# A change to a kernel

A Trainium2 kernel in raw Bass. Each change is traced through the code before it is run; then its result is given, and at the end why.

## The inputs

From the reference program:

~~~python
kernel_name = 'mk_flamingo_gated_d2_seqx_r8_60c9e1'
~~~

The reference program's inputs, by name, type and shape:

~~~text
x: float32 [8, 128, 512]
ctx_4096: float32 [8, 128, 512]
mask_SxS2_bk0: bool [128, 128]
g_xattn: float32 [2]
g_ffn: float32 [2]
L0_xattn_Wq: float32 [512, 4096]
L0_xattn_Wk: float32 [512, 512]
L0_xattn_Wv: float32 [512, 512]
L0_xattn_Wo: float32 [4096, 512]
L0_ffn_gate_w: float32 [512, 8]
L0_ffn_up_w: float32 [512, 1024]
L0_ffn_down_w: float32 [1024, 512]
L0_ffn_fc1_w: float32 [512, 256]
L0_ffn_fc2_w: float32 [256, 512]
L0_ffn_expert_w: float32 [256, 256]
L0_ffn_ln_gamma: float32 [512]
L0_ffn_ln_beta: float32 [512]
L1_xattn_w_q: float32 [512, 512]
L1_xattn_w_k: float32 [128, 512]
L1_xattn_w_v: float32 [128, 512]
L1_xattn_w_out: float32 [512, 512]
L1_ffn_gate_w: float32 [8, 512]
L1_ffn_gate_b: float32 [8]
L1_ffn_expert_w: float32 [8, 512, 512]
L1_ffn_expert_b: float32 [8, 512]
~~~

## The kernel

This version passes the check below. Parts that the changes do not touch are left out, as marked.

~~~python
from contextlib import ExitStack
import concourse.bass as bass
from concourse import mybir
ALU = mybir.AluOpType
ACT = mybir.ActivationFunctionType
F32 = mybir.dt.float32
F32R = mybir.dt.float32r
U8 = mybir.dt.uint8
U32 = mybir.dt.uint32
I32 = mybir.dt.int32
AX_X = mybir.AxisListType.X
P = 128
B = 8
D = 512
KT = D // P
HALF = 4
LN_EPS = 1e-5
KVH = 4
GROUP = 8
QUAD = 4
NQUAD = KVH * GROUP // QUAD
STEPS = NQUAD * B
KEYS = 2 * P
# ... lines 24 to 27 left out
HT1 = P // D1
M1 = H1 // HT1
SHARE1 = H1 // G1
UNITS1 = B * G1
SCALE1 = float(D1) ** -0.5
MASKED = -3.0e38
NE = 8
TILES = B + NE - 1
CHOICE = 6
INT = 1024
LAT = 256
IT = INT // P
LT = LAT // P
def program(nc, x, ctxT, mask, g_xattn, g_ffn, Wq, Wk, Wv, Wo, gate0, up_w, down_w, fc1_w, fc2_w,
            latent_w, ln_gamma, ln_beta, wqT, wkT, wvT, woutT, gate1T, gate1_b, expertT, expert_b, out):
    ctx = ExitStack()
    with ctx:
        def sb(name, shape, dt=F32):
            return ctx.enter_context(nc.sbuf_tensor(name, shape, dt))
        def sem(name):
            return ctx.enter_context(nc.semaphore(name))
        PS = ctx.enter_context(nc.psum_tensor("PS", [P, 8, 512], F32))
        bank = [PS[:, k, :] for k in range(8)]
        X = sb("X", [P, B, D])
# ... lines 52 to 93 left out
        END = (NE + 1) * 4096
        arena = sb("arena", [P, END], F32R)
        arena_end = sb("arena_end", [P, 1024 + P + 2 * KT * NE], F32R)
        late = sb("late", [P, 2048])
        def region(at, words):
            return arena[:, at:at + words] if at < END else arena_end[:, at - END:at - END + words]
        HT = region(0, 8192).rearrange("p (s k t) -> p s k t", s=2, k=KT)
        RA, RB, RC, RD, RE = 8192, 16384, 24576, 32768, 37888
        Wk_r = region(RB, 4096).rearrange("p (s k n) -> p s k n", s=2, k=KT)
        Wv_r = region(RB + 4096, 4096).rearrange("p (s k n) -> p s k n", s=2, k=KT)
        CT = region(RC, 8192).rearrange("p (s k t) -> p s k t", s=2, k=KT)
        wk1_r = region(RA + 4096, 1024).rearrange("p (s k n) -> p s k n", s=2, k=KT)
        wv1_r = region(RA + 5120, 1024).rearrange("p (s k n) -> p s k n", s=2, k=KT)
        stage = region(RD, 4096).rearrange("p (j s n) -> p j s n", j=4, s=2)
        Wq_r = region(RA, 8192).rearrange("p (j s k n) -> p j s k n", j=2, s=2, k=KT)
        Wo_r = region(RB, 8192).rearrange("p (j s h n) -> p j s h n", j=2, s=2, h=QUAD)
        qT = region(RC, 8192).rearrange("p (j s h t) -> p j s h t", j=2, s=2, h=QUAD)
        Kb = region(RD, 1024).rearrange("p (j s t) -> p j s t", j=2, s=2)
        Vb = region(RD + 1024, 1024).rearrange("p (j s k n) -> p j s k n", j=2, s=2, k=2)
        PT = region(RD + 2048, 2048).rearrange("p (s k n) -> p s k n", s=2, k=2)
        OT = region(RD + 4096, 1024).rearrange("p (s n) -> p s n", s=2)
        up_r = region(RA, 8192).rearrange("p (s k n) -> p s k n", s=2, k=KT)
        down_r = region(RB, 8192).rearrange("p (s k n) -> p s k n", s=2, k=IT)
        actT = region(RC, 8192).rearrange("p (s k t) -> p s k t", s=2, k=IT)
        xlT = region(RC, 2048).rearrange("p (s k t) -> p s k t", s=2, k=LT)
# ... lines 119 to 124 left out
        KB = region(RB, 8192).rearrange("p (m s h t) -> p m s h t", m=M1, s=2, h=HT1)
        qT1 = region(RC, 8192).rearrange("p (f s m t) -> p f s m t", f=2, s=2, m=M1)
        OT1 = region(RD, 2048).rearrange("p (j s k t) -> p j s k t", j=2, s=2, k=KT)
        maskr = region(RD + 2048, 512)
# ... lines 129 to 132 left out
        XST = region(0, 2048).rearrange("p (j s k t) -> p j s k t", j=2, s=2, k=KT)
        ys = late.rearrange("p (j n) -> p j n", j=4)
        onehT = region(2048, B * P)[0:NE, :]
        ebias_r = region(RD + 4096, 1024).rearrange("p (s n) -> p s n", s=2)[0:NE]
        zeros = region(RD + 4096, 512).bitcast(F32)
        ebias = V1.rearrange("p b g d -> p (b g d)")[0:NE, 0:D]
        table = late[:, 1024:1536]
        before = table[:, 0:P]
        ones = table[:, P:2 * P]
        starts = table[:, 256:264]
        earlier = table[:, 264:328].rearrange("p (e f) -> p e f", e=NE)
        iota_tiles = table[:, 328:328 + TILES]
        tiles_of = table[:, 416:424]
        first_of = table[:, 424:432]
        slotf = table[:, 432:440]
        blockf = table[:, 440:440 + TILES]
        routing = late[:, 1536:1536 + P]
        gwords = 2 * KT * NE
        gw = region(RE, gwords).rearrange("p (s k n) -> p s k n", s=2, k=KT)
        identr = region(RE + gwords, P)
        def gate_wide(k):
            at = [RE + part * KT * NE + k * NE for part in range(2)]
            return region(at[0], P), region(at[1], P)
        Kscr = nc.dram_tensor("Kscr", [KVH, B, P, 2, KEYS], F32).ap()
        Vscr = nc.dram_tensor("Vscr", [KVH, B, P, 2, 2, P], F32).ap()
        Xscr = nc.dram_tensor("Xscr", [TILES * P, D], F32).ap()
        Yscr = nc.dram_tensor("Yscr", [TILES * P, D], F32).ap()
# ... lines 160 to 205 left out
        eb_loaded = sem("eb_loaded")
        eb_hi = sem("eb_hi")
# ... lines 208 to 227 left out
        mask_made = sem("mask_made")
        kb_zero = sem("kb_zero")
        kb_loaded = [sem(f"kb_loaded{m}") for m in range(M1)]
        q1_mm = sem("q1_mm")
        q1_hi = sem("q1_hi")
# ... lines 233 to 246 left out
        y1_acc = sem("y1_acc")
        tables_made = sem("tables_made")
        xscr_zero = sem("xscr_zero")
        ex_lo = sem("ex_lo")
        g1_rank = sem("g1_rank")
# ... lines 252 to 272 left out
        def kv_jobs(part):
            out = []
            for half in range(2):
                out += [("K", part, h, half) for h in range(KVH)]
                out += [("V", part, half * HALF + b) for b in range(HALF)]
            return out
        JOBS = kv_jobs(0) + [("k1", 0), ("k1", 1), ("v1", 0), ("v1", 1), ("v1t", 0), ("v1t", 1)] + kv_jobs(1)
        HAS_LO = [j[0] in ("K", "V", "k1") for j in JOBS]
        LOS = [sum(HAS_LO[:n + 1]) for n in range(len(JOBS))]
        STORE = [sum(j[0] in "KV" for j in JOBS[:n]) for n in range(len(JOBS))]
        NCTX = 16
        NA = 16
        C_WQ0 = 2
        C_WO0 = C_WQ0 + KT
        C_STEP = C_WO0 + QUAD
        C_UP = C_STEP + STEPS - B
        C_FC = C_UP + 8
        C_DOWN = C_FC + 5
        C_WQ1 = C_DOWN + IT
        C_WOUT = C_WQ1 + KT
        C_EX = C_WOUT + KT
        C_POOL = C_EX + 7 * KT
        C_ALL = C_EX + NE * KT
        ORDER = [6, 5, 7, 2, 1, 3, 4, 0]
# ... lines 297 to 309 left out
        def raw_as(c, parts):
            return raw[:, c % 4, :].rearrange("p (k n) -> p k n", k=parts)
        def mlp_chunk(c):
# ... lines 313 to 323 left out
            if c < C_WQ1:
                k = c - C_DOWN
                return down_v[:, k, :], down_r[:, 0, k, :], down_r[:, 1, k, :], raw[:, c % 4, :]
            if c < C_WOUT:
                k = c - C_WQ1
                return wq1_v[:, k, :], wq1_r[:, 0, k, :], wq1_r[:, 1, k, :], raw[:, c % 4, :]
            k = c - C_WOUT
            return wout_v[:, k, :], wout_r[:, 0, k, :], wout_r[:, 1, k, :], raw[:, c % 4, :]
        def first_chunk(a):
            k, kind = a % 4, a // 4
            if a < 2 * KT:
                k, kind = a // 2, a % 2
            if kind == 0:
                return Wk_v[:, k, :], Wk_r[:, 0, k, :], Wk_r[:, 1, k, :]
            if kind == 2:
                return Wv_v[:, k, :], Wv_r[:, 0, k, :], Wv_r[:, 1, k, :]
            t = 0 if kind == 1 else 512
            return ctx_v[:, k, t:t + 512], CT[:, 0, k, t:t + 512], CT[:, 1, k, t:t + 512]
        def f32(ap):
            return ap.bitcast(F32)
        def product(pe, acc, w, m, first, last):
            pe.matmul(acc, w[0], m[0], start=first, stop=False)
            pe.matmul(acc, w[0], m[1], start=False, stop=False)
            return pe.matmul(acc, w[1], m[0], start=False, stop=last)
        def contract(pe, acc, pairs):
            for n, (w, m) in enumerate(pairs):
                mm = product(pe, acc, w, m, n == 0, n == len(pairs) - 1)
            return mm
        def hilo(buf, *at):
            return buf[(slice(None), 0) + at], buf[(slice(None), 1) + at]
        def steps_of(eng, step):
            for c in range(B):
                step(0, c)
            with eng.Fori(0, 3) as i:
                for c in range(B, B + 16):
                    step(i, c)
            for c in range(B, B + 10):
                step(3, c)
        def number(i, c):
            return 16 * i + c if isinstance(i, int) else None
        def step_chunk(c):
            k, at = c % B, (c // B + 1) % 2
            return hilo(Wq_r[:, at], k) if k < KT else hilo(Wo_r[:, at], k - KT)
        def lnbank(t):
            return bank[6 + t % 2] if t < 3 * B else bank[7]
        def expert_chunk(c):
            e, k = ORDER[(c - C_EX) // KT], (c - C_EX) % KT
            return ex_v[e, k], Ex[e][:, 0, k, :], Ex[e][:, 1, k, :]
        def expert_block_free(eng, c):
            e, k = ORDER[(c - C_EX) // KT], (c - C_EX) % KT
            if k == 0 and e == 1:
                eng.wait_ge(s1_mm, UNITS1)
            if k == 0 and e == 0:
                eng.wait_ge(y1_mm, B)
        A = slice(None)
        block = ctx.enter_context(nc.Block())
        @block.sync
        def _(sp):
            def load_first(a):
                if a >= 8:
                    sp.wait_ge(a_lo, a - 7)
                sp.dma_start(work[:, a % 8, :], first_chunk(a)[0]).then_inc(a_loaded[a % 8], 16)
            def load_raw(c, src, dst=None):
                if c >= 4:
                    sp.wait_ge(chunk_split, c - 3)
                sp.dma_start(raw[:, c % 4, :] if dst is None else dst, src).then_inc(raw_loaded[c % 4], 16)
            def load_late(c):
                src, _, _, dst = mlp_chunk(c)
                load_raw(c, src, dst)
            def load_x(b):
                sp.dma_start(X[:, b, :], x[b]).then_inc(x_loaded[b], 16)
            for a in range(8):
                load_first(a)
            load_x(0)
            load_x(1)
            for g, src in enumerate((g_xattn, g_ffn)):
                sp.dma_start(graw[:, 2 * g:2 * g + 2], src.rearrange("(a n) -> a n", a=1).broadcast_to([P, 2])
                             ).then_inc(small_loaded, 16)
            sp.dma_start(graww, gate0.rearrange("(k p) n -> p k n", p=P)).then_inc(small_loaded, 16)
            sp.dma_start(gw1[:, :, :], gate1T.rearrange("(k p) n -> p k n", p=P)).then_inc(small_loaded, 16)
            sp.dma_start(gb1[:, :], gate1_b.rearrange("(a n) -> a n", a=1).broadcast_to([P, NE])
                         ).then_inc(small_loaded, 16)
            sp.dma_start(mask8[:, :], mask).then_inc(small_loaded, 16)
            for a in range(8, 12):
                load_first(a)
            for b in range(2, B):
                load_x(b)
            for a in range(12, NA):
                load_first(a)
            load_raw(0, wkT.rearrange("(k p) n -> p k n", p=P), raw_as(0, KT))
            load_raw(1, wvT.rearrange("(k p) n -> p k n", p=P), raw_as(1, KT))
            for k in range(2):
                load_raw(C_WQ0 + k, Wq_v[k, :, 0:512])
            for n, job in enumerate(JOBS):
                if job[0] not in ("K", "V"):
                    continue
                s = STORE[n]
                sp.wait_ge(kv_lo, LOS[n])
                for part in range(2):
                    if job[0] == "K":
                        _, cl, h, half = job
                        dst = Kscr[h, half * HALF:(half + 1) * HALF, :, part, cl * P:(cl + 1) * P].rearrange("b p t -> p b t")
                        src = stage[:, s % 4, part, :].rearrange("p (b t) -> p b t", b=HALF)
                    else:
                        _, cl, b = job
                        dst = Vscr[:, b, :, part, cl, :].rearrange("h p n -> p h n")
                        src = stage[:, s % 4, part, :].rearrange("p (h n) -> p h n", h=KVH)
                    sp.dma_start(dst, f32(src)).then_inc(kv_stored[s % 4], 16)
                if s in (5, 6):
                    load_raw(C_WQ0 + s - 3, Wq_v[s - 3, :, 0:512])
            sp.dma_start(gam, ln_gamma.rearrange("(a n) -> a n", a=1).broadcast_to([P, D])).then_inc(gb_loaded, 16)
            sp.dma_start(bet, ln_beta.rearrange("(a n) -> a n", a=1).broadcast_to([P, D])).then_inc(gb_loaded, 16)
            for k in range(QUAD):
                load_raw(C_WO0 + k, Wo_v[k])
            def load_K(i, c):
                src = Kscr[bass.ds(i + c // 16, 1), c % B].rearrange("a p s t -> (a p) s t")
                sp.dma_start(f32(Kb[:, c % 2]), src).then_inc(k_loaded[c % 2], 16)
            def load_V(i, c):
                src = Vscr[bass.ds(i + c // 16, 1), c % B].rearrange("a p s k n -> (a p) s k n")
                sp.dma_start(f32(Vb[:, c % 2]), src).then_inc(v_loaded[c % 2], 16)
            def load_step_chunk(i, c):
                j1, k = c // B + 1, c % B
                if k < KT:
                    src = Wq_v[k, :, bass.ds(1024 * i + 512 * j1, 512)]
                else:
                    src = Wo_v[bass.ds(8 * i + QUAD * j1 + k - KT, 1)].rearrange("a p n -> (a p) n")
                sp.wait_ge(chunk_split, C_STEP + 16 * i + c - 3)
                sp.dma_start(raw[:, (C_STEP + c) % 4, :], src).then_inc(raw_loaded[(C_STEP + c) % 4], 16)
            for s in range(4):
                sp.wait_ge(kv_stored[s], 16 * 2 * 8)
            load_K(0, 0)
            def step(i, c):
                n = number(i, c)
                if n is None or n < STEPS:
                    if n is None or n >= 2:
                        sp.wait_ge(o_mm, 16 * i + c - 1)
                    load_V(i, c)
                if n is None or n + 1 < STEPS:
                    if n is None or n >= 1:
                        sp.wait_ge(s_mm, 2 * (16 * i + c))
                    load_K(i, c + 1)
                if n is None or n < STEPS - B:
                    load_step_chunk(i, c)
                elif n < STEPS:
                    load_late(C_UP + n - (STEPS - B))
            steps_of(sp, step)
            for c in range(C_UP + 8, C_EX):
                load_late(c)
            def load_expert(c):
                if c - 4 >= C_POOL:
                    sp.wait_ge(ex_lo, c - 3 - C_POOL)
                    sp.dma_start(raw[:, c % 4, :], expert_chunk(c)[0]).then_inc(raw_loaded[c % 4], 16)
                else:
                    load_raw(c, expert_chunk(c)[0])
            sp.wait_ge(kb_zero, 1)
            for u in range(B * M1):
                b, m = u // M1, u % M1
                if u >= M1:
                    sp.wait_ge(s1_mm, 2 * (u - M1) + 2)
                for h in range(HT1):
                    g = (m * HT1 + h) // (H1 // G1)
                    sp.dma_start(f32(KB[D1 * h:D1 * (h + 1), m, :, h, :]), f32(KT1[D1 * g:D1 * (g + 1), :, b * P:(b + 1) * P])
                                 ).then_inc(kb_loaded[m], 16)
                if u % 2 == 0 and u // 2 < TILES:
                    if u == 0:
                        sp.wait_ge(tables_made, 1)
                    sp.dma_start(Xscr[u // 2 * P:(u // 2 + 1) * P], zeros).then_inc(xscr_zero, 16)
                if u in (6, 13, 18, 23, 28):
                    for k in range(KT):
                        load_expert(C_EX + KT * (6, 13, 18, 23, 28).index(u) + k)
            for c in range(C_EX + 5 * KT, C_ALL):
                load_expert(c)
                if c == C_EX + 6 * KT:
                    sp.wait_ge(o1_mm, UNITS1)
                    sp.dma_start(ebias, expert_b).then_inc(eb_loaded, 16)
            def load_tile(j):
                sp.dma_start(xs_raw[:, j % 4, :], Xscr[j * P:(j + 1) * P]).then_inc(xs_loaded[j % 4], 16)
            sp.wait_ge(scattered, 16 * B)
            for j in range(4):
                load_tile(j)
            for j in range(TILES):
                if j + 4 < TILES:
                    sp.wait_ge(xs_T, j + 1)
                    load_tile(j + 4)
                sp.wait_ge(y_copied, j + 1)
                sp.dma_start(Yscr[j * P:(j + 1) * P], ys[:, j % 4, :]).then_inc(y_stored[j % 4], 16)
            for b in range(B):
                sp.wait_ge(e_acc, b + 1)
                sp.dma_start(out[b], X[:, b, :]).then_inc(out_stored, 16)
            sp.wait_ge(out_stored, 16 * B)
        @block.gpsimd
        def _(pool):
            made = [0]
            def link(ins):
                made[0] += 1
                ins.then_inc(consts_made, 1)
                pool.wait_ge(consts_made, made[0])
            link(pool.memset(ident[:, :], 0.0))
            link(pool.affine_select(out=ident[:, :], in_=ident[:, :], compare_op=ALU.not_equal, fill=1.0, base=0,
                                    pattern=[[-1, P]], channel_multiplier=1))
            link(pool.iota(iota8[:, :], pattern=[[1, NE]], base=0, channel_multiplier=0,
                           allow_small_or_imprecise_dtypes=True))
            link(pool.memset(mhalf[:, :], -0.5))
            link(pool.memset(V1[:, :, :, :], 1.0))
            def ln_power(t):
                b = t % B
                pool.wait_ge(ln_stat, t + 1)
                pool.tensor_tensor(rstd[:, b:b + 1], vareps[:, b:b + 1], mhalf[:, :], ALU.pow).then_inc(ln_rstd, 1)
            own = [0]
            def split(src, hi, lo):
                pool.tensor_copy(hi, src).then_inc(chunk_hi, 1)
                own[0] += 1
                pool.wait_ge(chunk_hi, own[0])
                pool.tensor_tensor(lo, src, f32(hi), ALU.subtract).then_inc(chunk_split, 1)
            def split_static(c, src, hi, lo):
                pool.wait_ge(raw_loaded[c % 4], 16 * (c // 4 + 1))
                split(src, hi, lo)
            def late_low(c):
                _, hi, lo, src = mlp_chunk(c)
                pool.wait_ge(late_hi, c - C_UP + 1)
                pool.tensor_tensor(lo, src, f32(hi), ALU.subtract).then_inc(chunk_split, 1)
            for t in range(4):
                ln_power(t)
            split_static(0, raw_as(0, KT), wk1_r[:, 0], wk1_r[:, 1])
            split_static(1, raw_as(1, KT), wv1_r[:, 0], wv1_r[:, 1])
            for t in range(4, B):
                ln_power(t)
            for k in range(KT):
                c = C_WQ0 + k
                split_static(c, raw[:, c % 4, :], Wq_r[:, 0, 0, k, :], Wq_r[:, 0, 1, k, :])
            pool.wait_ge(kv_mm, len(JOBS))
            for h in range(QUAD):
                c = C_WO0 + h
                split_static(c, raw[:, c % 4, :], Wo_r[:, 0, 0, h, :], Wo_r[:, 0, 1, h, :])
            def step(i, c):
                n = number(i, c)
                if n is not None and n >= STEPS - 5 and n - (STEPS - 5) < B:
                    ln_power(B + n - (STEPS - 5))
                if n is None or n < STEPS:
                    pr = prob[:, c % 2, :].rearrange("p (h t) -> p h t", h=QUAD)
                    pool.wait_ge(s_rcp, 16 * i + c + 1)
                    pool.tensor_tensor(pr, pr, rinv[:, c % 2, :].unsqueeze(2).broadcast_to([P, QUAD, KEYS]), ALU.mult
                                       ).then_inc(p_norm, 1)
                if n is None or n < STEPS - B:
                    hi, lo = step_chunk(c)
                    pool.wait_ge(step_hi, 16 * i + c + 1)
                    pool.tensor_tensor(lo, raw[:, (C_STEP + c) % 4, :], f32(hi), ALU.subtract).then_inc(chunk_split, 1)
                if n is not None and STEPS - 4 <= n < STEPS:
                    for k in range(2):
                        late_low(C_UP + 2 * (n - (STEPS - 4)) + k)
            steps_of(pool, step)
            ln_power(2 * B - 1)
            for c in range(C_FC, C_DOWN):
                late_low(c)
            def z_power(b):
                pool.wait_ge(z_stat, b + 1)
                pool.tensor_tensor(zrs[:, b:b + 1], zve[:, b:b + 1], mhalf[:, :], ALU.pow).then_inc(z_rstd, 1)
            for u in range(IT):
                late_low(C_DOWN + u)
            pool.wait_ge(gb_made, 2)
            pool.wait_ge(ln_row, 2 * B)
            for b in range(B):
                pool.tensor_tensor(X[:, b, :], X[:, b, :], bet, ALU.add).then_inc(xbeta, 1)
            for b in range(HALF):
                z_power(b)
                ln_power(2 * B + b)
            for k in range(KT):
                late_low(C_WQ1 + k)
            for b in range(HALF, B):
                z_power(b)
                ln_power(2 * B + b)
            pool.wait_ge(m_down, B)
            pool.memset(f32(region(RB, 8192)), 0.0).then_inc(kb_zero, 1)
            pool.memset(zeros, 0.0).then_inc(tables_made, 1)
            for k in range(KT):
                late_low(C_WOUT + k)
            pool.wait_ge(q1_mm, 2 * M1)
            def split_expert(c):
                split_static(c, raw[:, c % 4, :], *expert_chunk(c)[1:])
            for c in range(C_EX, C_EX + 2):
                split_expert(c)
            steps_made = [1]
            def table_link(ins):
                steps_made[0] += 1
                ins.then_inc(tables_made, 1)
                pool.wait_ge(tables_made, steps_made[0])
            for b in range(B - 1):
                ln_power(3 * B + b)
                if b == 4:
                    pool.wait_ge(s1_mm, UNITS1 // 2)
                for c in {0: (2, 3), 1: range(4, 8), 2: range(8, 12), 4: range(12, 16)}.get(b, ()):
                    split_expert(C_EX + c)
            for m in range(M1):
                pool.wait_ge(kb_loaded[m], 16 * HT1 * B)
            table_link(pool.memset(table[:, :], 1.0))
            table_link(pool.affine_select(out=before, in_=ones, compare_op=ALU.is_gt, fill=0.0, base=0,
                                          pattern=[[1, P]], channel_multiplier=-1))
            table_link(pool.affine_select(out=earlier, in_=earlier, compare_op=ALU.is_gt, fill=0.0, base=0,
                                          pattern=[[1, NE], [-1, NE]], channel_multiplier=0))
            table_link(pool.iota(starts, pattern=[[P, NE]], base=0, channel_multiplier=0,
                                 allow_small_or_imprecise_dtypes=True))
            table_link(pool.iota(iota_tiles, pattern=[[1, TILES]], base=0, channel_multiplier=0,
                                 allow_small_or_imprecise_dtypes=True))
            for c in range(C_EX + 4 * KT, C_POOL):
                if c == C_EX + 6 * KT:
                    ln_power(4 * B - 1)
                _, hi, lo = expert_chunk(c)
                pool.wait_ge(ex_hi, c - C_EX - 4 * KT + 1)
                pool.tensor_tensor(lo, raw[:, c % 4, :], f32(hi), ALU.subtract).then_inc(chunk_split, 1)
            pool.wait_ge(slots_made, 1)
            pool.wait_ge(xscr_zero, 16 * TILES)
            for b in range(B):
                pool.wait_ge(xn_rows, b + 1)
                pool.indirect_dma_start(Xscr, bass.IndirectOffsetOnAxis(slot[:, b:b + 1], 0), work[:, b, :], None
                                        ).then_inc(scattered, 16)
            for k in range(4):
                pool.wait_ge(y_stored[k], 16 * len(range(k, TILES, 4)))
            pool.wait_ge(scattered, 16 * B)
            for b in range(B):
                pool.indirect_dma_start(work[:, b, :], None, Yscr, bass.IndirectOffsetOnAxis(slot[:, b:b + 1], 0)
                                        ).then_inc(yrow_loaded[b], 16)
        @block.scalar
        def _(act):
            def first_hi(a):
                act.wait_ge(a_loaded[a % 8], 16 * (a // 8 + 1))
                act.copy(first_chunk(a)[1], work[:, a % 8, :]).then_inc(a_hi, 1)
            def job_hi(n):
                kind = JOBS[n][0]
                act.wait_ge(kv_mm, n + 1)
                if kind in ("K", "V"):
                    s = STORE[n]
                    if s >= 4:
                        act.wait_ge(kv_stored[s % 4], 32 * (s // 4))
                    dst, src = stage[:, s % 4, 0, :], bank[n % 4]
                elif kind == "k1":
                    t = JOBS[n][1] * 512
                    dst, src = KT1[:, 0, t:t + 512], bank[n % 4]
                elif kind == "v1":
                    dst, src = work[:, 6 + JOBS[n][1], :], bank[n % 4]
                else:
                    half = JOBS[n][1]
                    dst = V1[:, half * HALF:(half + 1) * HALF, :, 0:D1]
                    src = bank[n % 4].rearrange("p (b g d) -> p b g d", b=HALF, g=G1)
                    act.wait_ge(consts_made, 5)
                act.copy(dst, src).then_inc(kv_hi, 1)
            def ln_high(t):
                b = t % B
                act.wait_ge(ln_T, t + 1)
                act.copy(HT[:, 0, :, b * P:(b + 1) * P], lnbank(t).rearrange("p (k t) -> p k t", k=KT)).then_inc(ln_hi, 1)
            for a in range(8):
                first_hi(a)
            act.wait_ge(small_loaded, 16 * 6)
            act.activation(gate[:, :], graw[:, :], ACT.Tanh).then_inc(gates_tanh, 1)
            act.copy(gw[:, 0], graww).then_inc(gatew_hi, 1)
            for a in range(8, 12):
                first_hi(a)
            job_hi(0)
            job_hi(1)
            first_hi(12)
            first_hi(13)
            job_hi(2)
# ... lines 685 to 693 left out
            def late_high(c):
                _, hi, _, src = mlp_chunk(c)
                act.wait_ge(raw_loaded[c % 4], 16 * (c // 4 + 1))
                act.copy(hi, src).then_inc(late_hi, 1)
            def q_high(index, h, half):
                act.wait_ge(q_mm, index + 1)
                act.activation(qT[:, half, 0, h, :], bank[6 + h % 2], ACT.Copy, scale=SCALE0).then_inc(q_hi, 1)
            for h in range(QUAD):
                q_high(h, h, 0)
            def step(i, c):
# ... lines 704 to 728 left out
                if n is None or n < STEPS - B:
                    if n is None:
                        act.wait_ge(q_mm if c % B < KT else y_mm, 16 * i + B * (c // B))
                    elif c == 0:
                        act.wait_ge(kv_mm, len(JOBS))
# ... lines 734 to 741 left out
            ln_high(2 * B - 2)
            act.wait_ge(o_mm, STEPS)
            late_high(C_FC)
            late_high(C_FC + 1)
            act.wait_ge(y_mm, STEPS)
            late_high(C_FC + 2)
            late_high(C_FC + 3)
            for half in range(2):
                if half:
                    act.wait_ge(ln_stat, 2 * B + 3)
                act.wait_ge(m_gateT, half + 1)
                act.copy(logitT, bank[3][0:NE, :]).then_inc(m_gate_row, 1)
                if not half:
                    ln_high(2 * B - 1)
                    late_high(C_FC + 4)
                for k in range(LT):
                    act.wait_ge(m_xl, 4 * half + k + 1)
                    act.copy(xlT[:, 0, k, :], bank[k]).then_inc(m_xl_hi, 1)
                if half:
                    ln_high(2 * B)
                    ln_high(2 * B + 1)
                for k in range(LT):
                    act.wait_ge(m_xl, 4 * half + LT + k + 1)
                    act.copy(eoT[:, 0, k, :], bank[2 + k]).then_inc(m_xl_hi, 1)
                if half:
                    ln_high(2 * B + 2)
                    ln_high(2 * B + 3)
                def act_high(u):
                    act.wait_ge(m_sq, u + 1)
                    act.copy(actT[:, 0, u % IT, :], hrow[:, u % 2, :]).then_inc(m_sq_hi, 1)
                for u in range(IT * half, IT * half + IT):
                    if not half:
                        late_high(C_DOWN + u)
                    act.wait_ge(m_up, u + 1)
                    if u % IT < 2:
                        act.wait_ge(ln_T, 2 * B + 4 * half)
                    if u >= 2:
                        act.wait_ge(m_sq_lo, u - 1)
                    act.activation(hrow[:, u % 2, :], bank[u % 4], ACT.Relu).then_inc(m_relu, 1)
                    if u % IT:
                        act_high(u - 1)
                act_high(IT * half + IT - 1)
            act.wait_ge(m_up, 2 * IT)
            for k in range(KT):
                late_high(C_WQ1 + k)
            def q1_high(n):
                half, m = n // M1, n % M1
                act.wait_ge(q1_mm, n + 1)
                act.activation(qT1[:, half, 0, m, :], bank[n % 4], ACT.Copy, scale=SCALE1
                               ).then_inc(q1_hi, 1)
            for b in (4, 5):
                ln_high(2 * B + b)
            for n in range(2 * M1):
                q1_high(n)
                if n in (1, 2):
                    ln_high(2 * B + 5 + n)
            for k in range(KT):
                late_high(C_WOUT + k)
            expert_highs = [C_EX + 4 * KT]
            def expert_high(n):
                for c in range(expert_highs[0], expert_highs[0] + n):
                    expert_block_free(act, c)
                    act.wait_ge(raw_loaded[c % 4], 16 * (c // 4 + 1))
                    act.copy(expert_chunk(c)[1], raw[:, c % 4, :]).then_inc(ex_hi, 1)
                expert_highs[0] += n
            for w in range(UNITS1 + 10):
                if w >= 12 and (w - 12) % G1 == 0 and (w - 12) // G1 < B:
                    b = (w - 12) // G1
                    act.wait_ge(o1_T, b + 1)
                    act.copy(OT1[:, b % 2, 0], bank[7].rearrange("p (k t) -> p k t", k=KT)).then_inc(o1_hi, 1)
                if w >= 17 and (w - 17) % G1 == 0:
                    b = (w - 17) // G1
                    act.wait_ge(ln_T, 3 * B + b + 1)
                    act.copy(hrow[:, b % 2, :], bank[7]).then_inc(g1_xt, 1)
                if 2 <= w < UNITS1 + 2:
                    v = w - 2
                    act.wait_ge(p1_T, v + 1)
                    if v >= 4:
                        act.wait_ge(o1_mm, v - 3)
                    act.copy(probT1[:, v % 4, :], bank[3 + v % 2]).then_inc(p1_copy, 1)
                if w < UNITS1:
                    act.wait_ge(s1_sub, w + 1)
                    act.activation(prob1[:, w % 4, :], prob1[:, w % 4, :], ACT.Exp).then_inc(s1_exp, 1)
                if w == UNITS1 + 8:
                    act.wait_ge(eb_loaded, 16)
                    act.copy(ebias_r[:, 0], ebias).then_inc(eb_hi, 1)
                if w >= UNITS1:
                    expert_high((1, 1, 2, 1, 1, 1, 1, 1, 1, 2)[w - UNITS1])
            act.wait_ge(g1_T, 1)
            act.copy(onehT, PS[0:NE, 6:8, :].rearrange("p a n -> p (a n)")).then_inc(g1_copy, 1)
            expert_high(C_ALL - expert_highs[0])
            def tile_high(j):
                act.wait_ge(xs_T, j + 1)
                if j >= 2:
                    act.wait_ge(e_mm, j - 1)
                act.copy(XST[:, j % 2, 0], bank[4 + j % 2].rearrange("p (k t) -> p k t", k=KT)).then_inc(xs_hi, 1)
            act.wait_ge(b1_mm, B)
            tile_high(0)
            for j in range(TILES):
                if j + 1 < TILES:
                    tile_high(j + 1)
                act.wait_ge(e_mm, j + 1)
                if j >= 4:
                    act.wait_ge(y_stored[j % 4], 16 * (j // 4))
                act.copy(ys[:, j % 4, :], bank[j % 4]).then_inc(y_copied, 1)
        @block.vector
        def _(dve):
            links = [0]
            def link(ins):
                links[0] += 1
                ins.then_inc(chain, 1)
                dve.wait_ge(chain, links[0])
            def first_lo(a):
                _, hi, lo = first_chunk(a)
                dve.wait_ge(a_hi, a + 1)
                dve.tensor_tensor(lo, work[:, a % 8, :], f32(hi), ALU.subtract).then_inc(a_lo, 1)
            def ln_stats(t):
                b = t % B
                if t < B:
                    dve.wait_ge(x_loaded[b], 16)
                link(dve.bn_stats(stats[:, t % 2, :], X[:, b, :]))
                link(dve.bn_aggr(meanvar[:, b, :], stats[:, t % 2, :]))
                dve.tensor_scalar(vareps[:, b:b + 1], meanvar[:, b, 1:2], LN_EPS, None, ALU.add).then_inc(ln_stat, 1)
            def ln_rows(t):
                b = t % B
                dve.wait_ge(ln_rstd, t + 1)
                if t % B >= 2:
                    dve.wait_ge(ln_T, t - 1)
                dve.tensor_scalar(hrow[:, t % 2, :], X[:, b, :], meanvar[:, b, 0:1], rstd[:, b:b + 1],
                                  ALU.subtract, ALU.mult).then_inc(ln_row, 1)
            def ln_low(t):
                b = t % B
                hi, lo = hilo(HT, A, slice(b * P, (b + 1) * P))
                dve.wait_ge(ln_hi, t + 1)
                dve.tensor_tensor(lo, lnbank(t).rearrange("p (k t) -> p k t", k=KT), f32(hi), ALU.subtract).then_inc(ln_lo, 1)
            def job_lo(n):
                if not HAS_LO[n]:
                    return
                dve.wait_ge(kv_hi, n + 1)
                if JOBS[n][0] == "k1":
                    t = JOBS[n][1] * 512
                    hi, lo = hilo(KT1, slice(t, t + 512))
                else:
                    hi, lo = stage[:, STORE[n] % 4, 0, :], stage[:, STORE[n] % 4, 1, :]
                dve.tensor_tensor(lo, bank[n % 4], f32(hi), ALU.subtract).then_inc(kv_lo, 1)
            dve.wait_ge(consts_made, 2)
            dve.tensor_copy(identr, ident[:, :]).then_inc(identr_made, 1)
            for a in range(8):
                first_lo(a)
            dve.wait_ge(gatew_hi, 1)
            dve.tensor_tensor(gw[:, 1], graww, f32(gw[:, 0]), ALU.subtract).then_inc(gatew_lo, 1)
            ln_stats(0)
            ln_stats(1)
            for a in range(8, 12):
                first_lo(a)
            ln_rows(0)
            ln_rows(1)
            ln_stats(2)
            ln_stats(3)
            job_lo(0)
            job_lo(1)
            first_lo(12)
            first_lo(13)
            job_lo(2)
            first_lo(14)
            first_lo(15)
            job_lo(3)
            for t in range(4, B):
                ln_stats(t)
            job_lo(4)
            for b in range(B):
# ... lines 913 to 918 left out
            def q_low(index, h, half):
                dve.wait_ge(q_hi, index + 1)
                dve.scalar_tensor_tensor(out=qT[:, half, 1, h, :], in0=bank[6 + h % 2], scalar=SCALE0,
                                         in1=f32(qT[:, half, 0, h, :]), op0=ALU.mult, op1=ALU.subtract).then_inc(q_lo, 1)
# ... lines 923 to 928 left out
            def maxima(i, c, k):
                dve.wait_ge(s_mm, 2 * (16 * i + c) + k + 1)
                dve.tensor_reduce(nmax[:, c % 2, 2 * k:2 * k + 2], bank[k].rearrange("p (h t) -> p h t", h=2),
                                  AX_X, ALU.max, negate=True).then_inc(s_max, 1)
# ... lines 933 to 969 left out
            def act_low(u):
                dve.wait_ge(m_sq_hi, u + 1)
                dve.tensor_tensor(actT[:, 1, u % IT, :], hrow[:, u % 2, :], f32(actT[:, 0, u % IT, :]), ALU.subtract
                                  ).then_inc(m_sq_lo, 1)
            def z_part(b):
                dve.wait_ge(m_down, b + 1)
                link(dve.tensor_tensor(zrow[:, b % 2, :], bank[4 + b % 2], work[:, b % HALF, :], ALU.add))
                link(dve.bn_stats(stats[:, b % 2, :], zrow[:, b % 2, :]))
                link(dve.bn_aggr(zmv[:, b, :], stats[:, b % 2, :]))
                dve.tensor_scalar(zve[:, b:b + 1], zmv[:, b, 1:2], LN_EPS, None, ALU.add).then_inc(z_stat, 1)
            def z_add(b):
                z = zrow[:, b % 2, :]
                dve.wait_ge(z_rstd, b + 1)
                link(dve.tensor_scalar(z, z, zmv[:, b, 0:1], zrs[:, b:b + 1], ALU.subtract, ALU.mult))
                link(dve.tensor_tensor(z, z, gam, ALU.mult))
                dve.wait_ge(xbeta, b + 1)
                link(dve.tensor_tensor(X[:, b, :], X[:, b, :], z, ALU.add))
                ln_stats(2 * B + b)
            for half in range(2):
# ... lines 989 to 1022 left out
                if half:
# ... lines 1024 to 1039 left out
                    ln_rows(2 * B + 7)
                else:
                    for b in range(HALF):
                        z_part(b)
# ... lines 1044 to 1047 left out
            def q1_low(n):
                half, m = n // M1, n % M1
                hi, lo = hilo(qT1[:, half], m)
                dve.wait_ge(q1_hi, n + 1)
                dve.scalar_tensor_tensor(out=lo, in0=bank[n % 4], scalar=SCALE1, in1=f32(hi),
                                         op0=ALU.mult, op1=ALU.subtract).then_inc(q1_lo, 1)
            for n in range(2 * M1):
                q1_low(n)
                if n in (1, 2):
                    ln_low(2 * B + 5 + n)
            def choose(b, part):
                if part == 0:
                    dve.wait_ge(g1_mm, b + 1)
                else:
                    dve.wait_ge(g1_part, CHOICE * b + part)
                if part == 0:
# ... lines 1064 to 1070 left out
                elif part == 4:
                    done = dve.tensor_scalar(oneh[:, b, :], iota8[:, :], idxf[:, :], None, ALU.is_equal)
                else:
                    done = dve.tensor_tensor(chosen[:, b + 1, :], chosen[:, b, :], oneh[:, b, :], ALU.add)
                done.then_inc(g1_part, 1)
            def slot_rows(b):
                if b == 0:
                    dve.wait_ge(p1_T, UNITS1)
                    dve.wait_ge(o1_mm, UNITS1)
                dve.tensor_scalar(work[:, b, :], X[:, b, :], meanvar[:, b, 0:1], rstd[:, b:b + 1],
                                  ALU.subtract, ALU.mult).then_inc(xn_rows, 1)
# ... lines 1082 to 1132 left out
            dve.tensor_tensor(ebias_r[:, 1], ebias, f32(ebias_r[:, 0]), ALU.subtract).then_inc(eb_lo, 1)
            dve.wait_ge(tables_made, 6)
            sq = routing[:, 0:NE * NE].rearrange("p (e f) -> p e f", e=NE)
            dve.wait_ge(g1_rank, 1)
# ... lines 1137 to 1146 left out
            dve.tensor_copy(slot[:, :], slotf).then_inc(slots_made, 1)
            tl = routing[:, 0:TILES * NE].rearrange("p (j e) -> p j e", j=TILES)
            link(dve.tensor_tensor(tl, first_of.unsqueeze(1).broadcast_to([P, TILES, NE]),
                                   iota_tiles.unsqueeze(2).broadcast_to([P, TILES, NE]), ALU.is_le))
            link(dve.tensor_reduce(blockf, tl, AX_X, ALU.add))
            link(dve.tensor_scalar(blockf, blockf, -1.0, float(NE + 1), ALU.mult, ALU.add))
            dve.tensor_copy(tile_block[0:1, 0:TILES], blockf[0:1, :]).then_inc(blocks_made, 1)
            for b in range(B):
                if b < KT:
# ... lines 1156 to 1160 left out
                dve.scalar_tensor_tensor(out=X[:, b, :], in0=bank[6 + b % 2], scalar=gate[:, 3:4], in1=X[:, b, :],
                                         op0=ALU.mult, op1=ALU.add).then_inc(b1_acc, 1)
            for j in range(TILES):
                dve.wait_ge(xs_hi, j + 1)
                dve.tensor_tensor(XST[:, j % 2, 1], bank[4 + j % 2].rearrange("p (k t) -> p k t", k=KT),
# ... lines 1166 to 1172 left out
        def _(pe):
            def ln_transpose(t):
                if t < 3 * B and t % B >= 2:
                    pe.wait_ge(ln_lo, t - 1)
                pe.wait_ge(ln_row, t + 1)
                for k in range(KT):
                    mm = pe.transpose(lnbank(t)[:, k * P:(k + 1) * P], hrow[:, t % 2, k * P:(k + 1) * P], ident[:, :])
                mm.then_inc(ln_T, 1)
            def tokens(buf, k, t0, n):
                return hilo(buf, k, slice(t0, t0 + n))
            def job(n):
                kind = JOBS[n][0]
                if n >= 4:
                    if HAS_LO[n - 4]:
                        pe.wait_ge(kv_lo, LOS[n - 4])
                    else:
                        pe.wait_ge(kv_hi, n - 3)
                acc = bank[n % 4]
                if kind == "K":
                    _, part, h, half = JOBS[n]
                    src = HT if part else CT
                    for k in range(KT):
                        if n == 0:
                            pe.wait_ge(a_lo, 2 * k + 2)
                        mm = product(pe, acc, tokens(Wk_r, k, h * P, P), tokens(src, k, half * 512, 512), k == 0, k == KT - 1)
                elif kind == "V":
                    _, part, b = JOBS[n]
                    src = HT if part else CT
                    mm = contract(pe, acc, [(tokens(src, k, b * P, P), tokens(Wv_r, k, 0, 512)) for k in range(KT)])
                elif kind in ("k1", "v1"):
                    w, half = wk1_r if kind == "k1" else wv1_r, JOBS[n][1]
                    mm = contract(pe, acc, [(tokens(w, k, 0, P), tokens(CT, k, half * 512, 512)) for k in range(KT)])
                else:
                    half = JOBS[n][1]
                    for b in range(HALF):
# ... lines 1208 to 1228 left out
            def queries(at, acc, slot, h, half):
                return contract(pe, acc, [(tokens(Wq_r[:, slot], k, h * P, P), tokens(HT, k, half * 512, 512))
                                          for k in range(KT)]).then_inc(q_mm, 1)
# ... lines 1232 to 1236 left out
            def step(i, c):
                n = number(i, c)
                half, bb = c // QUAD % 2, c % QUAD
                if n is None or n < STEPS:
                    pe.wait_ge(q_lo, 16 * i + QUAD * (c // QUAD) + QUAD)
                    pe.wait_ge(k_loaded[c % 2], 128 * i + 16 * (c // 2 + 1))
                    for k in range(2):
                        if n is not None and n == 0:
                            pe.wait_ge(kv_lo, LOS[-1])
                        else:
                            pe.wait_ge(s_exp, 2 * (16 * i + c - 1) + k + 1)
                        for h in (2 * k, 2 * k + 1):
# ... lines 1249 to 1287 left out
            def gate_logits(half):
                pe.wait_ge(gatew_lo, 1)
                pe.wait_ge(identr_made, 1)
                contract(pe, bank[3], [(gate_wide(k), tokens(HT, k, half * 512, 512)) for k in range(KT)]).then_inc(m_gateT, 1)
            def gate_rows(half):
                pe.wait_ge(m_gate_row, half + 1)
                for b in range(HALF):
                    mm = pe.transpose(bank[3][:, b * NE:(b + 1) * NE], logitT[:, b * P:(b + 1) * P], ident[0:NE, 0:NE])
                mm.then_inc(m_gate, 1)
            def latent(half):
                pe.wait_ge(chunk_split, C_FC + 2)
                for m in range(LT):
                    mm = contract(pe, bank[m], [(tokens(fc1_r, k, m * P, P), tokens(HT, k, half * 512, 512)) for k in range(KT)])
                    mm.then_inc(m_xl, 1)
            def latent_expert(half):
                pe.wait_ge(chunk_split, C_FC + 3)
                pe.wait_ge(m_xl_lo, 4 * half + LT)
                pe.wait_ge(m_route, half + 1)
                for m in range(LT):
                    mm = contract(pe, bank[2 + m], [(tokens(lat_r, k, m * P, P), hilo(xlT, k)) for k in range(LT)])
                    mm.then_inc(m_xl, 1)
            def latent_out(half):
                pe.wait_ge(chunk_split, C_FC + 5)
                pe.wait_ge(m_xl_lo, 4 * half + 2 * LT)
                for b in range(HALF):
                    r = half * HALF + b
                    if r >= 2:
                        pe.wait_ge(m_fc2_out, r - 1)
                    mm = contract(pe, bank[4 + b % 2], [(tokens(eoT, k, b * P, P), (fc2_r[0][:, k, :], fc2_r[1][:, k, :])) for k in range(LT)])
                    mm.then_inc(m_fc2, 1)
            def up(half):
                pe.wait_ge(chunk_split, C_UP + 8)
                for u in range(IT * half, IT * half + IT):
                    if u % IT < 4:
                        pe.wait_ge(m_xl_lo, 4 * half + 2 * LT)
                    else:
                        pe.wait_ge(m_relu, u - 3)
                    mm = contract(pe, bank[u % 4], [(tokens(up_r, k, (u % IT) * P, P), tokens(HT, k, half * 512, 512))
                                                    for k in range(KT)])
                    mm.then_inc(m_up, 1)
            def down(b):
                if b % HALF < 2:
                    pe.wait_ge(m_fc2_out, HALF * (b // HALF + 1))
                else:
                    pe.wait_ge(z_stat, b - 1)
                for k in range(IT):
                    if b % HALF == 0:
                        pe.wait_ge(chunk_split, C_DOWN + k + 1)
                        pe.wait_ge(m_sq_lo, IT * (b // HALF) + k + 1)
                    mm = product(pe, bank[4 + b % 2], tokens(actT, k, (b % HALF) * P, P), hilo(down_r, k), k == 0, k == IT - 1)
                mm.then_inc(m_down, 1)
# ... lines 1339 to 1370 left out
            def queries1(n):
                half, m = n // M1, n % M1
                if n < 4:
                    pe.wait_ge(m_relu, 2 * IT)
                else:
                    pe.wait_ge(q1_lo, n - 3)
                mm = contract(pe, bank[n % 4], [(tokens(wq1_r, k, m * P, P), tokens(HT, k, half * 512, 512)) for k in range(KT)])
                mm.then_inc(q1_mm, 1)
            pe.wait_ge(chunk_split, C_WOUT)
            pe.wait_ge(ln_lo, 2 * B + HALF)
            for n in range(2 * M1):
                if n == M1:
                    pe.wait_ge(ln_lo, 3 * B)
                queries1(n)
# ... lines 1385 to 1389 left out
            for w in range(UNITS1 + 10):
                if w < UNITS1:
                    b, m, acc = w // G1, w % G1 // 2, bank[w % 3]
                    if w < 3:
                        pe.wait_ge(q1_lo, M1 + w + 1)
                    if w >= 3:
                        pe.wait_ge(s1_sub, w - 2)
# ... lines 1397 to 1402 left out
                if 2 <= w < UNITS1 + 2:
                    v = w - 2
                    pe.wait_ge(s1_exp, v + 1)
                    if v == 0:
                        pe.wait_ge(q1_lo, 2 * M1)
                    if v >= 2:
                        pe.wait_ge(p1_copy, v - 1)
# ... lines 1410 to 1449 left out
            pe.wait_ge(g1_part, CHOICE * B)
            pe.wait_ge(tables_made, 6)
            pe.wait_ge(s1_sub, UNITS1)
            pe.matmul(bank[2][:, 0:(B + 1) * NE], ones, chosen.rearrange("p b e -> p (b e)"), start=True, stop=False)
# ... lines 1454 to 1458 left out
            def block_of(j):
                return pe.value_load(tile_block[0:1, j:j + 1], min_val=1, max_val=NE)
# ... lines 1461 to 1471 left out
            def tile_transpose(j):
                pe.wait_ge(xs_loaded[j % 4], 16 * (j // 4 + 1))
                if j >= 2:
                    pe.wait_ge(xs_lo, j - 1)
                for k in range(KT):
                    mm = pe.transpose(bank[4 + j % 2][:, k * P:(k + 1) * P], xs_raw[:, j % 4, k * P:(k + 1) * P], ident[:, :])
                mm.then_inc(xs_T, 1)
            tile_transpose(0)
            pe.wait_ge(chunk_split, C_POOL)
            pe.wait_ge(ex_lo, C_ALL - C_POOL)
            for j in range(TILES):
                if j + 1 < TILES:
                    tile_transpose(j + 1)
                if j + 2 < TILES:
                    tile_blocks.append(block_of(j + 2))
                pe.wait_ge(xs_lo, j + 1)
# ... lines 1488 to 1492 left out
_ORDER = ["x", "ctxT", "mask", "g_xattn", "g_ffn", "Wq", "Wk", "Wv", "Wo", "gate0", "up_w", "down_w", "fc1_w", "fc2_w",
          "latent_w", "ln_gamma", "ln_beta", "wqT", "wkT", "wvT", "woutT", "gate1T", "gate1_b", "expertT", "expert_b"]
def kernel(**inputs):
# ... lines 1496 to 1516 left out
    for name in _ORDER:
        v = _np.ascontiguousarray(laid[name])
        arrays[f"in_{name}"] = v
        args.append(nc.dram_tensor(f"in_{name}", v.shape, _mybir.dt.from_np(v.dtype), kind="ExternalInput").ap())
    shape = a["x"].shape
    args.append(nc.dram_tensor("out_0", shape, _mybir.dt.float32, kind="ExternalOutput").ap())
# ... lines 1523 to 1526 left out
~~~

## The check

Each version is built for the chip and then run in the instruction-level simulator with its race detector on. The run must end, and the outputs must be finite and agree with the reference within bounds. A version can fail by a data race, a semaphore race, a deadlock, NaN or inf, wrong values, a read of memory that it has not written, or a refusal by the build. The simulator fills memory that was never written with NaN and refuses most reads of bytes that still belong to an earlier tile. The race detector takes semaphore waits and drains, with what follows from them, as order. Queue order serves between TensorE's matmuls and transposes, except in the row-tile case below; on another engine it does not order a compute instruction's write after an earlier compute instruction's read, whatever the distance. It also counts as data races, when nothing orders them, two engines on one PSUM bank and 32-partition quadrant, reads included; two matmuls from different row tiles of one tiling mode into one bank and quadrant; and two Pool instructions in which different Q7 cores both read or both write the same 16 partitions, the cores being counted from each operand's start partition. A wait on an engine's compute instruction covers its earlier compute instructions. Most reads of SBUF or PSUM bytes last written under another tensor's name are refused, padding included.

## Change 1, to the kernel above

~~~diff
--- before.py
+++ after.py
@@ -475,19 +475,16 @@
                     sp.dma_start(raw[:, c % 4, :], expert_chunk(c)[0]).then_inc(raw_loaded[c % 4], 16)
                 else:
                     load_raw(c, expert_chunk(c)[0])
-            sp.wait_ge(kb_zero, 1)
             for u in range(B * M1):
                 b, m = u // M1, u % M1
-                if u >= M1:
+                if u < M1:
+                    sp.wait_ge(kb_zero, u + 1)
+                else:
                     sp.wait_ge(s1_mm, 2 * (u - M1) + 2)
                 for h in range(HT1):
                     g = (m * HT1 + h) // (H1 // G1)
                     sp.dma_start(f32(KB[D1 * h:D1 * (h + 1), m, :, h, :]), f32(KT1[D1 * g:D1 * (g + 1), :, b * P:(b + 1) * P])
                                  ).then_inc(kb_loaded[m], 16)
-                if u % 2 == 0 and u // 2 < TILES:
-                    if u == 0:
-                        sp.wait_ge(tables_made, 1)
-                    sp.dma_start(Xscr[u // 2 * P:(u // 2 + 1) * P], zeros).then_inc(xscr_zero, 16)
                 if u in (6, 13, 18, 23, 28):
                     for k in range(KT):
                         load_expert(C_EX + KT * (6, 13, 18, 23, 28).index(u) + k)
@@ -593,10 +590,15 @@
                 z_power(b)
                 ln_power(2 * B + b)
             pool.wait_ge(m_down, B)
-            pool.memset(f32(region(RB, 8192)), 0.0).then_inc(kb_zero, 1)
+            for m in range(M1):
+                pool.memset(f32(region(RB + 2048 * m, 2048)), 0.0).then_inc(kb_zero, 1)
             pool.memset(zeros, 0.0).then_inc(tables_made, 1)
-            for k in range(KT):
-                late_low(C_WOUT + k)
+            pool.wait_ge(tables_made, 1)
+            for j in range(TILES):
+                pool.dma_start(Xscr[j * P:(j + 1) * P], zeros).then_inc(xscr_zero, 16)
+                if j == TILES // 2:
+                    for k in range(KT):
+                        late_low(C_WOUT + k)
             pool.wait_ge(q1_mm, 2 * M1)
             def split_expert(c):
                 split_static(c, raw[:, c % 4, :], *expert_chunk(c)[1:])
@@ -824,6 +826,7 @@
                     act.activation(prob1[:, w % 4, :], prob1[:, w % 4, :], ACT.Exp).then_inc(s1_exp, 1)
                 if w == UNITS1 + 8:
                     act.wait_ge(eb_loaded, 16)
+                    act.wait_ge(xscr_zero, 16 * TILES)
                     act.copy(ebias_r[:, 0], ebias).then_inc(eb_hi, 1)
                 if w >= UNITS1:
                     expert_high((1, 1, 2, 1, 1, 1, 1, 1, 1, 2)[w - UNITS1])
~~~

### Trace

1. Hunks in order.
 - SP: the single `sp.wait_ge(kb_zero, 1)` goes. Trips u < M1 now wait `kb_zero` ≥ u + 1, and later trips keep their `s1_mm` wait. The `Xscr` zero stores and SP's `tables_made` wait go.
 - Pool: the one memset of `region(RB, 8192)` becomes M1 memsets of 2048 words, each incrementing `kb_zero`. A Pool wait on `tables_made` is added. TILES Pool DMAs store `zeros` to `Xscr` with `xscr_zero`. `late_low(C_WOUT + k)` moves inside that loop at j == TILES // 2.
 - ACT: a wait `xscr_zero` ≥ 16 * TILES is added before the copy into `ebias_r[:, 0]`.

2. Sizes. wq1 chunks are 512 wide over M1 blocks of P columns (`tokens(wq1_r, k, m * P, P)`), so M1 = 4. `m = w % G1 // 2` then gives G1 = 8 and UNITS1 = 64, agreeing with the two units per trip in `2 * (u - M1) + 2`. The k1 output of 128 rows holds G1·D1, so D1 = 16 and HT1 = 8. TILES = 8 + 8 - 1 = 15.

3. Do the four memsets tile exactly what each m block needs? `KB` is `"p (m s h t)"` over 8192 words with m outermost, so a block is 8192 / 4 = 2048 words: s = 2, h = 8, t = 128. Block m starts at RB + 2048·m: 16384, 18432, 20480, 22528. The last ends at 24576 = RC. END is 9·4096 = 36864, so `region` stays within `arena`. The same bytes are zeroed under the same tensor name, with a float32 view as before. Coverage is exact.

4. Can a K load land before its zeroing? Trip u = 0 has m = 0 and waits for 1; u = 1 waits for 2; u = 3 waits for 4. Trip 4 has m = 0 and waits `s1_mm` ≥ 2. SP issues in program order, so all later trips also follow the wait for 4. The increments all come from Pool memsets, and a wait on an engine's compute instruction covers its earlier compute instructions, so value u + 1 identifies memset u. The last trip, u = 31, waits `s1_mm` ≥ 56. No load precedes its zeros.

5. Can PE read off-diagonal zeros of block m without order? The printed part of the unit loop shows m per unit; the lines that read `KB` are left out. The loads of block m signal `kb_loaded[m]` after SP saw `kb_zero` ≥ m + 1, so a wait on that load carries the memset with it, and the memset for block m lies wholly inside block m. A `kb_zero` wait elsewhere in left-out lines is not visible, and none is assumed.

6. Memsets against earlier users of RB: `pool.wait_ge(m_down, B)` still stands ahead, so all `down_r` reads by PE are complete. The four writes are disjoint and start at partition 0, so each Q7 core keeps its own partitions.

7. `zeros` lies at RD + 4096 = 36864 = END, so it is `arena_end` words 0 to 511. It is memset with `tables_made` incremented to 1. Are the Pool DMAs ordered after the memset? Pool program order alone would not suffice for a DMA reading SBUF, but `pool.wait_ge(tables_made, 1)` stands between. The zeros were previously guarded by SP's equal wait. Source is [128, 512] float32, destination 128 rows of 512 float32, with no cast; the Trainium skill's DMA page lists GpSimd as a legal issuer of plain DMAs. Legal and ordered.

8. Does the extra Pool wait upset the `tables_made` count? It adds no increment. `steps_made = [1]` then waits 2 to 6 through five `table_link` calls, and DVE and PE wait for 6 as before. SP's lost wait protected only the lost stores: its `ebias` load targets `V1`, guarded by `o1_mm`.

9. `xscr_zero` counts: 15 DMAs at 16 each give 240. Both waiters ask for 240, the complete total, so no partial completion can meet a wait. The skill's DMA page says only the full increment means landed data, and here the full sum is demanded. No other printed incrementer remains.

10. `Xscr` write after write: the zeros now go through the Pool queue, as do the scatters. Queue sharing gives no order between two DMAs' writes, but `pool.wait_ge(xscr_zero, 16 * TILES)` still precedes the first scatter. SP's `load_tile` follows `scattered` ≥ 128. Closed.

11. ACT copying into `ebias_r[:, 0]`: this is `arena_end` words 0 to 511 on partitions 0 to 7, the same bytes the zero stores read. The added `xscr_zero` ≥ 240 wait makes every store complete first. DVE writes `ebias_r[:, 1]` at words 512 to 1023, outside `zeros`. The hazard of moving the readers to another queue is closed.

12. Could something hang? Pool issues stores 0 to 7, then `late_low(C_WOUT)` waits for `late_hi` from ACT's `late_high(C_WOUT + k)`. That stands after `q1_high`, which needs PE `queries1` and DVE `q1_low`; PE's wait `chunk_split` ≥ C_WOUT was met by earlier Pool work. The chunks' own loads are in `load_late`, ahead of SP's K loop, with splits at least four back. Then stores 8 to 14 follow. ACT reaches its `xscr_zero` wait at w = 72, long after `late_high(C_WOUT)`, so no cycle forms.

13. SP at u = 6 calls `load_expert(C_EX)`, waiting `chunk_split` ≥ C_EX - 3, met by the first C_WOUT split at j == 7. SP holds nothing Pool needs before that: `kb_zero` and the raw loads are already past. Trips u < 6 depend on PE units, which need no Pool store. The `chunk_split` order stays C_WQ1, C_WOUT, C_EX. No circular wait.

14. The loop variable `m` and `j` in Pool are fresh there, and `k` is reused harmlessly. `split_expert` follows the same `q1_mm` wait. No buffer grows.

15. Weighing: the riskiest new access is the Pool DMAs' read of `zeros` against ACT's later write of `ebias_r[:, 0]`, closed by `act.wait_ge(xscr_zero, 16 * TILES)`. The memset side is closed by `pool.wait_ge(tables_made, 1)`, and the split zeroing by `kb_zero` ≥ u + 1. The remaining doubt is in the left-out `KB` readers. The forecast is that the version passes.

Verdict before the run: it passes the check (chance of passing: 88 in 100).

### Result

The version passed the check.

## Why change 1 passed

A near version failed with a data race:

~~~text
RaceCondition: Single-core race (core 0)
WRITE(arena_end) without proper synchronization with prior op READ(arena_end) that updates xscr_zero to 240, but this WRITE only waited on xscr_zero >= 0. The prior op is SDMA packets on SWDGE queue 0 (qPoolDynamic) engines 0,1,2,3,4,5,6,7,8,9,10,11,12,13,14,15 (#14 on engine 0).
Prior Instruction I-1466 :  PL DMACopy out=[dt.float32@Xscr_set+917504:[[512, 128], [1, 512]]] in=[dt.float32@arena_end_set:[[1216, 128], [1, 512]]] queue=qPoolDynamic mode=Copy oob_is_err=True cce_op=AluOpType.bypass single_packet=False ant_dge_precooked=False  update:S[xscr_zero]+=16
[cut]
~~~

From that version to this one:

~~~diff
--- before.py
+++ after.py
@@ -827,4 +827,5 @@
                 if w == UNITS1 + 8:
                     act.wait_ge(eb_loaded, 16)
+                    act.wait_ge(xscr_zero, 16 * TILES)
                     act.copy(ebias_r[:, 0], ebias).then_inc(eb_hi, 1)
                 if w >= UNITS1:
~~~

The weak place is `act.copy(ebias_r[:, 0], ebias)`. RD + 4096 = 36864 = END, so `zeros` and `ebias_r[:, 0]` are both `arena_end` words 0 to 511, the copy covering partitions 0 to 7. After the change the Pool queue's stores read those words.

The line that keeps it right is the added `act.wait_ge(xscr_zero, 16 * TILES)`, which asks for 240, the full count of 15 stores at 16 each. The near version lacks only this line. Its message names a WRITE of `arena_end` against I-1466, which reads `arena_end_set` into `Xscr_set+917504`; 917504 = 14 * 128 * 512, so this is the last store, j = 14. The write "only waited on xscr_zero >= 0". The writer's own line is cut, but the differing line stands just before the ACT copy.

The rule comes from the check and the message: a write by another engine than the DMA's issuer needs a wait that covers the earlier DMA's read. `eb_loaded` does not give one for the Pool stores.

In the starting kernel the same copy had no `xscr_zero` wait. Likely protection there: SP issued store 14 at u = 28 before the expert loads whose `raw_loaded` ACT awaits in `expert_high`, all on SP's queue. No message shows this.

On a chip. No chip run of this version is shown, and a pass in the simulator leaves that open.

The trace in hindsight. The forecast was right. Step 11 decided it: it found that the ACT copy rewrites the words the stores read, and quoted the wait for 240. Steps 7, 9 and 10 closed the memset, the count and the scatter.

Step 13 is false in "Trips u < 6 depend on PE units": trips 0 to 3 wait only for `kb_zero` 1 to 4, and only trips 4 and 5 wait on `s1_mm` (2 and 4). Its conclusion stands, since those memsets precede the Pool stores.

Step 5 rested on left-out readers of `KB`. The pass settles that doubt for the simulator, along with the deadlock questions of steps 12 and 13.

To carry over. When DMA stores move to another issuing queue, list each later write to their source buffer, under other region names too, and check that its engine has a wait that covers the stores, such as one for the full count of the stores' semaphore.
